# A change to a kernel

A Trainium2 kernel in raw Bass. Each change is traced through the code before it is run; then its result is given, and at the end why.

## The inputs

From the reference program:

~~~python
kernel_name = 'mk_macaron_d2_jaxref_r8_daa5a9'
~~~

The reference program's inputs, by name, type and shape:

~~~text
L0_attn_q: float32 [16, 256, 128]
L0_attn_w_qs: float32 [128, 1024]
L0_attn_w_ks: float32 [128, 1024]
L0_attn_w_vs: float32 [128, 1024]
L0_attn_w_rel_pos_k: float32 [192, 1024]
L0_attn_rel_embed_bias: float32 [1, 8, 1, 128]
L0_attn_rel_pos_bias: float32 [1, 8, 1, 128]
L0_attn_w_out: float32 [1024, 128]
L0_attn_b_out: float32 [128]
L0_ffn_wqkv: float32 [2, 128, 1536]
L0_ffn_q_scale: float32 [2, 64]
L0_ffn_k_scale: float32 [2, 64]
L0_ffn_wo: float32 [2, 512, 128]
L0_ffn_ln_g: float32 [2, 128]
L0_ffn_ln_b: float32 [2, 128]
L0_ffn_w1: float32 [2, 128, 682]
L0_ffn_b1: float32 [2, 682]
L0_ffn_w2: float32 [2, 341, 128]
L0_ffn_b2: float32 [2, 128]
L1_attn_in_w: float32 [128, 512]
L1_attn_in_b: float32 [512]
L1_attn_conv_w: float32 [4, 1, 256]
L1_attn_conv_b: float32 [256]
L1_attn_A: float32 [256, 16]
L1_attn_Dp: float32 [256]
L1_attn_B_w: float32 [256, 16]
L1_attn_B_b: float32 [16]
L1_attn_C_w: float32 [256, 16]
L1_attn_C_b: float32 [16]
L1_attn_dt_w: float32 [256, 256]
L1_attn_dt_b: float32 [256]
L1_attn_out_w: float32 [256, 128]
L1_attn_out_b: float32 [128]
L1_ffn_centroids: float32 [64, 128]
L1_ffn_expert_biases: float32 [64]
L1_ffn_Ws_up: float32 [128, 64]
L1_ffn_Ws_down: float32 [64, 128]
L1_ffn_W_up: float32 [64, 128, 64]
L1_ffn_W_down: float32 [64, 64, 128]
~~~

## The kernel

This version passes the check below. Parts that the changes do not touch are left out, as marked.

~~~python
import math
from contextlib import ExitStack
import numpy as np
import concourse.bass as bass
from concourse import mybir
F32 = mybir.dt.float32
BF16 = mybir.dt.bfloat16
ALU = mybir.AluOpType
ACT = mybir.ActivationFunctionType
AX = mybir.AxisListType.X
BATCH, SEQ, DIM = 16, 256, 128
GROUP_SEQS = 2
TOK = GROUP_SEQS * SEQ
TILES = TOK // 128
GROUPS = BATCH // GROUP_SEQS
DEPTH, LH, LD, WINDOW = 2, 8, 64, 64
INNER = LH * LD
HID = 341
HC = [(c * 128, min(128, HID - c * 128)) for c in range(3)]
AH, AD, REL = 8, 128, 192
EXPERTS, EF, TOP_K = 64, 64, 8
PAIRS = EXPERTS // 2
CH, STATES, CONV = 256, 16, 4
NEG = -3.0e38
class Signal:
    def __init__(self, sem):
        self.sem, self.n = sem, 0
    def mark(self, instruction):
        instruction.then_inc(self.sem, 1)
        self.n += 1
        return self.n
class Chain(Signal):
    def __init__(self, engine, sem):
        super().__init__(sem)
        self.engine = engine
    def link(self, instruction):
        self.engine.wait_ge(self.sem, self.mark(instruction))
class Buffers:
    pass
def allocate(nc, ctx):
    b = Buffers()
    def sb(name, shape, dt=F32):
# ... lines 43 to 49 left out
    b.minus_half = sb("minus_half", [128, 1])
# ... lines 51 to 62 left out
    b.wqkv = sb("wqkv", [128, DEPTH, 3 * INNER])
# ... lines 64 to 91 left out
def shift_rows(nc, b, cols, src):
    v = nc.vector
    first, last = cols.start, cols.stop
    v.tensor_copy(b.xn[0:64, cols], src[0:64, cols])
    v.memset(b.xn[64:128, first:first + 1], 0.0)
    return v.tensor_copy(b.xn[64:128, first + 1:last], src[64:128, first:last - 1])
def keep_busy(nc, b, spare, n):
    for _ in range(n):
        nc.tensor.matmul(bank(b, spare), b.ident_bf[:], b.mask_bf[:, 0:128].unsqueeze(1).broadcast_to([128, 4, 128]), start=True, stop=True)
def bank(b, i, n=1):
    return b.psum[:, i * 512:(i + n) * 512]
def vec(b, name, n=128):
    at = b.vec_at[name]
    return b.vec_cols[0:n, at:at + 1]
class Carve:
    def __init__(self, b):
        self.b, self.at = b, 0
    def __call__(self, columns, dt=F32):
        words = columns if dt == F32 else columns // 2
        piece = self.b.work[:, self.at:self.at + words]
        self.at += words
        assert self.at <= WORK, self.at
        return piece if dt == F32 else piece.bitcast(dt)
def staged(b):
    carve = Carve(b)
    carve.at = WORK - STAGED
    return (carve(2 * 512).rearrange("p (c n) -> p c n", c=2), carve(2 * AH * AD).rearrange("p (c n) -> p c n", c=2),
            carve(DIM)[0:EXPERTS])
def weights(nc, b, A):
    with ExitStack() as ctx:
        sem = lambda name: ctx.enter_context(nc.semaphore(name))
# ... lines 123 to 125 left out
        rope = carve(4 * 2 * LD).rearrange("p (k s d) -> p k s d", k=4, s=2)
        pos, w_rel, centroids = staged(b)
        qk_scale = carve(2 * DEPTH * LD).rearrange("p (k l d) -> p k l d", k=2, l=DEPTH)
        rows_at, vector_loads = [0], []
        def vectors_of(name, source):
            first, n = rows_at[0], source.shape[0]
            for k in range(n):
                b.vec_at[name, k] = first + k
            vector_loads.append((vec_rows[first:first + n, 0:source.shape[1]], source))
# ... lines 135 to 149 left out
        for c, (at, n) in enumerate(HC):
            vectors_of(("b1_value", c), A["L0_ffn_b1"][:, at:at + n])
            vectors_of(("b1_gate", c), A["L0_ffn_b1"][:, HID + at:HID + at + n])
# ... lines 153 to 162 left out
        for l in range(DEPTH):
# ... lines 164 to 168 left out
            for c, (at, n) in enumerate(HC):
                loads += [(b.w2[0:n, l, c], A["L0_ffn_w2"][l, at:at + n, :])]
# ... lines 171 to 188 left out
        with nc.Block() as block:
# ... lines 190 to 197 left out
            def _(pool):
# ... lines 199 to 201 left out
                pool.memset(b.minus_half[:], -0.5)
# ... lines 203 to 211 left out
            def _(dve):
# ... lines 213 to 220 left out
                for l in range(DEPTH):
                    for qk in range(2):
                        sc = qk_scale[:, qk, l]
                        for s in range(2):
                            nc.vector.tensor_tensor(b.rope_w[:, l, 2 * qk, s], rope[:, 2 * qk, s], sc, ALU.mult)
                            nc.vector.tensor_tensor(b.rope_w[:, l, 2 * qk + 1, s, 0:32], rope[:, 2 * qk + 1, s, 0:32], sc[:, 32:64], ALU.mult)
                            nc.vector.tensor_tensor(b.rope_w[:, l, 2 * qk + 1, s, 32:64], rope[:, 2 * qk + 1, s, 32:64], sc[:, 0:32], ALU.mult)
# ... lines 228 to 250 left out
class Norm:
    def __init__(self, nc, b, sem, buffers=None):
# ... lines 253 to 263 left out
    def vector(self, dve, dst, banks, steps=(0, 1)):
        if 1 in steps:
            dve.wait_ge(self.inverse, 1)
            self.nc.vector.tensor_tensor(dst, self.rstd, bank(self.b, banks[0]), ALU.mult).then_inc(self.done, 1)
    def scalar(self, act, banks, steps=(0, 1)):
# ... lines 269 to 272 left out
        if 1 in steps:
            s.preload_act_table_set("natural_log_exp_and_others")
            act.wait_ge(self.variance, 1)
            s.activation(self.rstd, bank(b, banks[1]), ACT.Ln, bias=b.eps[:]).then_inc(self.logged, 1)
            act.wait_ge(self.logged, 1)
            s.activation(self.rstd, self.rstd, ACT.Exp, scale=-0.5).then_inc(self.inverse, 1)
class Semaphores:
    def __init__(self, nc):
        self.nc, self.ctx, self.held = nc, ExitStack(), []
        with nc.semaphore("lowest") as lowest:
            self.first = lowest.num
    def stage(self, prefix):
        def sem(name):
            self.held.append(self.ctx.enter_context(self.nc.semaphore(f"{prefix}_{name}", num=self.first + len(self.held))))
            return self.held[-1]
        return sem
    def clear(self):
        self.nc.all_engine_barrier(sems_to_clear=range(self.first, self.first + len(self.held)))
# ... lines 291 to 333 left out
class Beside:
    def __init__(self, guest):
        self.guest = guest
        self.at = {"tensor": 0, "scalar": 0, "vector": 0, "gpsimd": 0, "sync": 0}
    def steps(self, part, n, upto):
        first = self.at[part]
        last = max(first, upto) if upto else first + n
        last = min(last, self.guest.STEPS) if self.guest else first
        self.at[part] = last
        return range(first, last)
# ... lines 344 to 355 left out
    def sync(self, sp, upto=None):
        for k in self.steps("sync", 0, upto or self.at["vector"]):
# ... lines 358 to 378 left out
class Experts:
# ... lines 380 to 438 left out
    def scalar(self, act, k):
# ... lines 440 to 442 left out
        elif k == 2:
            act.wait_ge(self.chain, 1)
            nc.scalar.activation(self.prob[:], self.aff[:], ACT.Exp, scale=-1.0).then_inc(self.negated, 1)
        elif self.PRELUDE <= k <= self.PRELUDE + PAIRS:
# ... lines 447 to 451 left out
            nc.scalar.activation(self.tanh_h[p % self.turns][0:rows], bank(b, self.ups[p % self.turns])[0:rows], ACT.Tanh, scale=0.5).then_inc(self.tanh, 1)
    def gpsimd(self, pool, k):
        p = k - self.PRELUDE
        if 0 <= p < PAIRS:
# ... lines 456 to 458 left out
            pool.tensor_tensor(h, h, self.weights[p % self.SLOTS], ALU.mult).then_inc(self.gated, 1)
    def load_weights(self, sp, p):
        slot = p % self.SLOTS
        for n in range(2):
            sp.dma_start(self.weights[slot][n * EF:(n + 1) * EF], self.weight_rows[2 * p + n].partition_broadcast(EF)).then_inc(self.spread[slot], 16)
    def sync(self, sp, k):
        p = k - self.PRELUDE + self.SLOTS - 1
        if k == self.PRELUDE - 1:
# ... lines 467 to 469 left out
            for first in range(self.SLOTS - 1):
                self.load_weights(sp, first)
# ... lines 472 to 475 left out
    def vector(self, dve, k):
        nc, b = self.nc, self.b
        v, E = nc.vector, EXPERTS
        spread_out = lambda ap: ap.unsqueeze(2).broadcast_to([128, TILES, E])
        if k < 2:
            self.norm.vector(dve, self.xn, self.norm_banks, steps=(k,))
        elif k == 2:
            self.steps = steps = Chain(dve, self.chain)
            dve.wait_ge(self.affinity, 1)
            steps.link(v.tensor_tensor(self.biased[:], self.aff[:], b.expert_bias[:].unsqueeze(1).broadcast_to([128, TILES, E]), ALU.add))
# ... lines 486 to 488 left out
            for t in range(TILES):
                ins = v.match_replace(self.rest[:, t, :], self.top[:, t, :], self.biased[:, t, :], NEG)
            steps.link(ins)
            steps.link(v.tensor_tensor(self.chosen[:], self.rest[:], self.biased[:], ALU.not_equal))
        elif k == 3:
            steps, prob = self.steps, self.prob
            dve.wait_ge(self.negated, 1)
            steps.link(v.tensor_scalar(prob[:], prob[:], 1.0, None, ALU.add))
            steps.link(v.reciprocal(prob[:], prob[:]))
            steps.link(v.tensor_tensor(prob[:], prob[:], self.chosen[:], ALU.mult))
            steps.link(v.tensor_reduce(self.total, prob[:], AX, ALU.add))
            steps.link(v.tensor_scalar(self.total, self.total, 1e-8, None, ALU.add))
            steps.link(v.reciprocal(self.inverse, self.total))
            v.tensor_tensor(prob[:], prob[:], spread_out(self.inverse), ALU.mult).then_inc(self.routed, 1)
# ... lines 503 to 505 left out
        elif k <= self.PRELUDE + PAIRS:
# ... lines 507 to 511 left out
            v.scalar_tensor_tensor(out=self.gate_h[p % 3][0:rows], in0=self.tanh_h[p % self.turns][0:rows], scalar=1.0,
                                   in1=bank(b, self.ups[p % self.turns])[0:rows], op0=ALU.add, op1=ALU.mult).then_inc(self.silu, 1)
        elif k == self.STEPS - 1:
            dve.wait_ge(self.down, PAIRS + 1)
            v.scalar_tensor_tensor(out=b.x_late[:], in0=bank(b, self.sum_bank), scalar=0.25, in1=b.x_late[:],
                                   op0=ALU.mult, op1=ALU.add).then_inc(self.done, 1)
def first_and_third(nc, b, sems, name, weight_rows, early, late, load=None, transfers=([], None), carry=None, ahead=None, tail=None):
# ... lines 519 to 522 left out
    if early:
        space = FFN_SPACE if name == "third" or late else 0
        assert carve.at <= space
# ... lines 526 to 529 left out
def second(nc, b, sems, scratch, early, late):
    carve = Carve(b)
    beside = Beside(StateSpace(nc, b, sems.stage("ssm"), carve, scratch[1], alone=not early) if late else None)
    if early:
        attn_stage(nc, b, sems.stage("attn"), scratch[0], beside, carve.at)
    beside.rest(nc)
    sems.clear()
class StateSpace:
# ... lines 538 to 540 left out
    C_SLOTS = 5
    STEPS = PRELUDE + SCANS + 2 + 2
    class Tail:
        def __init__(self, nc, b, sem, bank_at):
            self.nc, self.b, self.bank_at = nc, b, bank_at
            self.steps, self.y_ready, self.out, self.added = sem("gate_steps"), sem("gated_ready"), sem("state_out_ready"), sem("state_out_added")
            carve = Carve(b)
            self.gated, self.x_c = (carve(2 * TOK).rearrange("p (c n) -> p c n", c=2) for _ in range(2))
            self.sums = b.pair[:].rearrange("p (c n) -> p c n", c=2)
# ... lines 550 to 554 left out
        def vector(self, dve):
            b, v = self.b, self.nc.vector
            gating = Chain(dve, self.steps)
            for c in range(2):
                gating.link(v.scalar_tensor_tensor(out=self.x_c[:, c], in0=self.x_c[:, c], scalar=vec(b, ("Dp", c)), in1=self.sums[:, c],
                                                   op0=ALU.mult, op1=ALU.add))
                v.tensor_tensor(self.gated[:, c], self.x_c[:, c], self.gated[:, c], ALU.mult).then_inc(self.y_ready, 1)
        def vector_done(self, dve):
            b = self.b
            dve.wait_ge(self.out, 1)
            self.nc.vector.scalar_tensor_tensor(out=b.x_late[:], in0=bank(b, self.bank_at), scalar=vec(b, ("ssm_out_b", 0)), in1=b.x_late[:],
                                                op0=ALU.add, op1=ALU.add).then_inc(self.added, 1)
        def tensor_done(self, pe):
            pe.wait_ge(self.added, 1)
    def __init__(self, nc, b, sem, carve, c_rows, alone):
# ... lines 570 to 578 left out
        self.spread_b, self.decay, self.driven, self.scanned, self.weighted, self.added = (
            sem("b_spread"), sem("decay_ready"), sem("drive_ready"), sem("scanned"), sem("weighted_ready"), sem("state_added"))
# ... lines 581 to 586 left out
        at = 2 * GROUP_SEQS * width
# ... lines 588 to 594 left out
        self.sums = b.pair[:].rearrange("p (c n) -> p c n", c=2)
# ... lines 596 to 599 left out
    def tensor(self, pe, k):
        nc, b = self.nc, self.b
        spread = lambda out, row: nc.tensor.matmul(out, b.fold32_bf[0:96, row:row + 1].broadcast_to([96, 128]), self.parts[0:96], start=True, stop=True)
# ... lines 603 to 634 left out
    def scalar(self, act, k):
# ... lines 636 to 639 left out
        elif k == 2:
            act.wait_ge(self.padded, 1)
            for c in range(2):
                act.wait_ge(self.projected, c + 1)
                nc.scalar.activation(self.z[:, c, :, 1:1 + SEQ], bank(b, self.BANKS[c]).rearrange("p (s n) -> p s n", s=GROUP_SEQS), ACT.Identity,
                                     bias=vec(b, ("in_b", c))).then_inc(self.z_ready, 1)
            for c in range(2):
                act.wait_ge(self.projected, c + 3)
                nc.scalar.activation(self.gate[:, c], bank(b, self.BANKS[2 + c]), ACT.Silu, bias=vec(b, ("in_b", 2 + c))).then_inc(self.gate_ready, 1)
        elif k == 3:
            for c in range(2):
                act.wait_ge(self.conv_ready, c + 1)
                nc.scalar.activation(self.x_c[:, c], self.conv[:, c], ACT.Silu, bias=vec(b, ("conv_b", c))).then_inc(self.x_ready, 1)
        elif k == 4:
# ... lines 654 to 656 left out
            nc.scalar.activation(self.e, self.e, ACT.Exp, scale=-1.0).then_inc(self.exped, 1)
# ... lines 658 to 662 left out
        elif 0 <= j < self.SCANS:
# ... lines 664 to 667 left out
            nc.scalar.activation(self.decays[j % 2], self.dt[:, j % 2], ACT.Exp, scale=b.A[:, j % 2, j // 2:j // 2 + 1]).then_inc(self.decay, 1)
    def load_c(self, queue, n):
        slot = n % self.C_SLOTS
        if n >= self.C_SLOTS:
            queue.wait_ge(self.weighted, n - self.C_SLOTS + 1)
        queue.dma_start(self.c_sb[slot], self.c_rows[n].partition_broadcast(128)).then_inc(self.c_loaded[slot], 16)
# ... lines 674 to 683 left out
    def weight(self, queue, engine, n):
# ... lines 685 to 687 left out
        engine.tensor_tensor(states, states, self.c_sb[n % self.C_SLOTS].unsqueeze(1).broadcast_to([128, 2, TOK]), ALU.mult).then_inc(self.weighted, 1)
    def gpsimd(self, pool, k):
# ... lines 690 to 693 left out
        elif k == 5:
            pool.memset(self.sums, 0.0).then_inc(self.added, 1)
        elif 3 <= j <= self.SCANS + 1 and j % 2 == 1:
# ... lines 697 to 700 left out
            pool.wait_ge(self.added, n + 1)
            pool.tensor_tensor(self.sums, self.sums, self.state_pairs[n % 2], ALU.add).then_inc(self.added, 1)
    def vector(self, dve, k):
# ... lines 704 to 708 left out
        elif k == 3:
            steps = Chain(dve, self.conv_steps)
            for c in range(2):
# ... lines 712 to 714 left out
                steps.link(v.tensor_scalar(dst, self.z[:, c, :, 0:SEQ], tap(0), None, ALU.mult))
                for n in range(1, CONV):
                    ins = v.scalar_tensor_tensor(out=dst, in0=self.z[:, c, :, n:n + SEQ], scalar=tap(n), in1=dst, op0=ALU.mult, op1=ALU.add)
# ... lines 718 to 721 left out
        elif k == 4:
            bc, rest, high, mid, parts = self.bc, self.rest, self.high, self.mid, self.parts
            split = Chain(dve, self.split_steps)
            dve.wait_ge(self.mixed, 1)
            s = slice(0, 2 * STATES)
            split.link(v.tensor_scalar(bc[s], bank(b, self.BANKS[0])[s], vec(b, ("bc_b", 0), 2 * STATES), None, ALU.add))
            split.link(v.tensor_copy(high[s], bc[s]))
            split.link(v.tensor_tensor(rest[s], bc[s], high[s], ALU.subtract))
            split.link(v.tensor_copy(mid[s], rest[s]))
# ... lines 731 to 734 left out
            for c in range(2):
                ins = v.tensor_scalar(self.dt[:, c], bank(b, self.BANKS[1 - c]), vec(b, ("dt_b", c)), None, ALU.add)
            ins.then_inc(self.dt_in, 1)
        elif k == 5:
            softplus = Chain(dve, self.softplus_steps)
            dve.wait_ge(self.exped, 1)
            v.tensor_scalar(self.w, self.e, 1.0, None, ALU.add).then_inc(self.plus_one, 1)
            dve.wait_ge(self.plus_one, 1)
            softplus.link(v.scalar_tensor_tensor(out=self.e, in0=self.w, scalar=-1.0, in1=self.e, op0=ALU.add, op1=ALU.subtract))
            softplus.link(v.scalar_tensor_tensor(out=self.dt, in0=self.dt, scalar=0.0, in1=self.e, op0=ALU.max, op1=ALU.subtract))
            dve.wait_ge(self.logged, 1)
            v.tensor_tensor(self.dt, self.dt, self.u, ALU.add).then_inc(self.dt_ready, 1)
            dve.wait_ge(self.dt_ready, 1)
            v.tensor_tensor(self.u, self.dt, self.x_c, ALU.mult).then_inc(self.u_ready, 1)
        elif 0 <= j <= self.SCANS + 1:
            if j == 0:
                dve.wait_ge(self.u_ready, 1)
            if 1 <= j <= self.SCANS:
# ... lines 753 to 755 left out
                if i >= 4 and i % 2 == 0:
                    dve.wait_ge(self.added, i // 2)
                drive = bank(b, self.BANKS[i % 2])
                for q in range(GROUP_SEQS):
                    at = slice(q * SEQ, (q + 1) * SEQ)
                    ins = v.tensor_tensor_scan(self.states[i % 4][:, at], self.decays[i % 2][:, at], drive[:, at], 0.0, ALU.mult, ALU.add)
                ins.then_inc(self.scanned, 1)
            if j < self.SCANS:
                dve.wait_ge(self.spread_b, j + 1)
                drive = bank(b, self.BANKS[j % 2])
                v.tensor_tensor(drive, self.u[:, j % 2], drive, ALU.mult).then_inc(self.driven, 1)
            if self.alone and j >= 3 and j % 2 == 1:
                self.weight(dve, v, (j - 3) // 2)
        elif k == self.STEPS - 2 and self.alone:
            dve.wait_ge(self.added, 1 + STATES)
            dve.wait_ge(self.gate_ready, 2)
            gated = Chain(dve, self.gate_steps)
            for c in range(2):
                gated.link(v.scalar_tensor_tensor(out=self.conv[:, c], in0=self.x_c[:, c], scalar=vec(b, ("Dp", c)), in1=self.sums[:, c],
                                                  op0=ALU.mult, op1=ALU.add))
                v.tensor_tensor(self.conv[:, c], self.conv[:, c], self.gate[:, c], ALU.mult).then_inc(self.y_ready, 1)
        elif k == self.STEPS - 1 and self.alone:
            dve.wait_ge(self.out, 1)
            v.scalar_tensor_tensor(out=b.x_late[:], in0=bank(b, self.BANKS[0]), scalar=vec(b, ("ssm_out_b", 0)), in1=b.x_late[:], op0=ALU.add, op1=ALU.add)
def attn_stage(nc, b, sem, scratch, beside, space):
    norm = Norm(nc, b, sem)
    after = Norm(nc, b, lambda name: sem(f"after_{name}"), (b.rstd[:], b.rstd[:]))
# ... lines 783 to 786 left out
    s_ready, summed, exped, inverted, normed = (sem("scores_ready"), sem("scores_summed"), sem("scores_exped"),
# ... lines 788 to 790 left out
    carve.at = space
    v_sb = carve(TILES * AH * AD).rearrange("p (t n) -> p t n", t=TILES)
    two = lambda n: [carve(n) for _ in range(2)]
    q_e, q_p, k_t = two(TOK), carve(TOK), two(TOK)
    pos = carve(TILES * SEQ).rearrange("p (t k) -> p t k", t=TILES)
    probs = [t.rearrange("p (t k) -> p t k", t=TILES) for t in two(TILES * SEQ)]
# ... lines 797 to 799 left out
    neg_max, sums, inv = (carve(2 * TILES).rearrange("p (a t) -> p a t", a=2) for _ in range(3))
    half = AH * AD // 2
# ... lines 802 to 806 left out
    def shifted(slot):
        return bass.AP(tensor=scratch.tensor, offset=slot * TILES * 128 * 384 + 127,
                       ap=[[383, 128], [128 * 384, TILES], [1, SEQ]])
    with nc.Block() as block:
        @block.tensor
        def _(pe):
# ... lines 813 to 817 left out
            for n in range(2 * TILES):
                if n >= 4:
                    pe.wait_ge(v_copied, n - 3)
                t, side = n // 2, n % 2
                nc.tensor.matmul(bank(b, n % 4), b.xn[:, t * 128:(t + 1) * 128], b.wv[:, side * half:(side + 1) * half],
# ... lines 823 to 825 left out
            def heads(h):
# ... lines 827 to 843 left out
            def distances(h, tiles):
# ... lines 845 to 847 left out
                for t in tiles:
                    if t == 3:
                        pe.wait_ge(p_copied, TILES * h + 1)
                    first = 128 if t % 2 == 0 else 0
                    nc.tensor.matmul(bank(b, DIST_BANKS[t])[:, 0:384], q_p[:, t * 128:(t + 1) * 128],
                                     b.rel_k[:, h, first:first + 384], start=True, stop=True).then_inc(p_ready, 1)
            def scores(h):
                pe.wait_ge(k_copied, h + 1)
                for s in range(GROUP_SEQS):
                    for t in range(2):
                        at = (2 * s + t) * 128
                        ins = nc.tensor.matmul(bank(b, SCORE_BANKS[s])[:, t * SEQ:(t + 1) * SEQ], q_e[h % 2][:, at:at + 128],
                                               k_t[h % 2][:, s * SEQ:(s + 1) * SEQ], start=True, stop=True)
                    ins.then_inc(s_ready, 1)
# ... lines 862 to 873 left out
            for i in range(ROUNDS):
                if 1 <= i <= AH:
                    scores(i - 1)
# ... lines 877 to 883 left out
                if i >= 2:
                    heads(i - 2)
# ... lines 886 to 896 left out
        def _(sp):
            for h in range(AH):
                slot = h % 2
# ... lines 900 to 902 left out
                sp.dma_start(scratch[slot].rearrange("t p k -> p t k"), dist).then_inc(p_stored, 16)
# ... lines 904 to 906 left out
                sp.dma_start(pos, shifted(slot)).then_inc(p_loaded, 16)
# ... lines 908 to 915 left out
        def _(act):
# ... lines 917 to 920 left out
            for n in range(2 * TILES):
# ... lines 922 to 924 left out
                nc.scalar.copy(v_sb[:, n // 2, n % 2 * half:(n % 2 + 1) * half], bank(b, n % 4)).then_inc(v_copied, 1)
            def queries_keys(h):
# ... lines 927 to 929 left out
                if h >= 2:
                    act.wait_ge(s_ready, GROUP_SEQS * (h - 1))
                scale = AD ** -0.5
                nc.scalar.activation(q_p, bank(b, 6), ACT.Identity, bias=vec(b, ("rel_pos", h)), scale=scale)
                nc.scalar.activation(q_e[h % 2], bank(b, 6), ACT.Identity, bias=vec(b, ("rel_embed", h)), scale=scale).then_inc(q_biased, 1)
# ... lines 935 to 942 left out
            def exps(h):
                for s in range(GROUP_SEQS):
                    act.wait_ge(summed, GROUP_SEQS * h + s + 1)
                    for t in range(2 * s, 2 * s + 2):
                        ins = nc.scalar.activation(probs[h % 2][:, t, :], probs[h % 2][:, t, :], ACT.Exp, scale=-1.0, bias=neg_max[:, h % 2, t:t + 1],
                                                   accum_out=sums[:, h % 2, t:t + 1])
                    ins.then_inc(exped, 1)
            def normalise(h):
                act.wait_ge(inverted, h + 1)
                for s in range(GROUP_SEQS):
                    for t in range(2 * s, 2 * s + 2):
                        ins = nc.scalar.activation(probs[h % 2][:, t, :], probs[h % 2][:, t, :], ACT.Identity, scale=inv[:, h % 2, t:t + 1])
# ... lines 955 to 979 left out
        def _(dve):
# ... lines 981 to 985 left out
            def negated_sums_and_minima(h):
# ... lines 987 to 989 left out
                for s in range(GROUP_SEQS):
                    n = GROUP_SEQS * h + s
                    dve.wait_ge(s_ready, n + 1)
                    for t in range(2 * s, 2 * s + 2):
                        ins = v.tensor_tensor_reduce(probs[h % 2][:, t, :], bank(b, SCORE_BANKS[s])[:, t % 2 * SEQ:(t % 2 + 1) * SEQ],
                                                     pos[:, t, :], -1.0, -NEG, ALU.add, ALU.min, neg_max[:, h % 2, t:t + 1])
# ... lines 996 to 1001 left out
            for i in range(ROUNDS):
# ... lines 1003 to 1008 left out
                if 1 <= i <= AH:
                    dve.wait_ge(exped, GROUP_SEQS * i)
                    v.reciprocal(inv[:, (i - 1) % 2], sums[:, (i - 1) % 2]).then_inc(inverted, 1)
                beside.vector(dve, upto=min(so_far(i, 3), PRELUDE + StateSpace.SCANS + 2))
            dve.wait_ge(projected, AH)
            v.scalar_tensor_tensor(out=b.x[:], in0=bank(b, 3), scalar=vec(b, ("b_out", 0)), in1=b.x[:],
                                   op0=ALU.add, op1=ALU.add).then_inc(x_done, 1)
# ... lines 1016 to 1044 left out
class Ahead:
# ... lines 1046 to 1052 left out
    def entry_tensor(self, pe, now, r):
        nc, b = self.nc, self.b
        if r == 0:
            pe.wait_ge(self.rows_in, 16)
            pe.wait_ge(now.p_copied, 2 * now.GROUPS)
# ... lines 1058 to 1110 left out
    def sync(self, sp):
        if self.dst is not None:
            sp.wait_ge(self.copied, 1)
            sp.dma_start(self.dst[bass.ds(self.g * TOK, TOK), :].rearrange("(t p) d -> p t d", p=128), self.b.rows[:]).then_inc(self.rows_out, 16)
    def sync_done(self, sp):
        if self.dst is not None:
            sp.wait_ge(self.rows_out, 16)
class LocalFfn:
    PASSES = DEPTH * GROUP_SEQS
    GROUPS = 6
    def __init__(self, nc, b, sem, space, carry=None, ahead=None, entered=False, tail=None):
        self.nc, self.b = nc, b
        self.carry, self.ahead, self.entered, self.tail = carry, ahead, entered, tail
        if entered:
            self.restored = sem("stream_restored")
# ... lines 1126 to 1133 stand in the diff
        self.o_copied_a, self.o_copied_v, self.mixed = sem("heads_copied_scalar"), sem("heads_copied_vector"), sem("mixed")
        self.y_ready, self.mixed_shifted, self.centred, self.h_squared = sem("y_ready"), sem("mixed_shifted"), sem("centred"), sem("hidden_squared")
        self.variance, self.logged, self.inverse, self.normed, self.affine = (
            sem("variance_ready"), sem("log_variance_ready"), sem("rstd_ready"), sem("normed"), sem("affine_done"))
        self.hidden, self.gelu, self.gated, self.out, self.y_done = sem("hidden_ready"), sem("gelu_ready"), sem("gated"), sem("down_ready"), sem("pass_done")
        carve = Carve(b)
        carve.at = space
        two = lambda n: [carve(n) for _ in range(2)]
        self.q_t, self.k_t = ([t.rearrange("p (j n) -> p j n", j=4) for t in two(4 * SEQ)] for _ in range(2))
        self.v_sb = [t.rearrange("p (t n) -> p t n", t=2) for t in two(2 * INNER)]
        self.raw, self.cosine, self.sine = two(2 * INNER), two(2 * INNER), two(2 * INNER)
        self.probs_near, self.probs_wide = two(512), two(512)
# ... lines 1146 to 1152 stand in the diff
    @staticmethod
    def mix_banks(i):
        return (4, 5) if i % 2 == 0 else (0, 1)
    def shifted_before(self, i):
        return i + 1 - (GROUP_SEQS if self.entered else 0)
    def project_tensor(self, pe, i, k):
        nc, b = self.nc, self.b
        l, cols = self.where(i)
        i -= self.first
        if k == 0 and self.shifted_before(i) > 0:
            pe.wait_ge(self.rows_shifted, self.shifted_before(i))
        for n in (2 * k, 2 * k + 1):
            out = bank(b, 4 + n % 2)
            if 10 * i + n >= 2:
                pe.wait_ge(self.evicted, 10 * i + n - 1)
            if k < 3:
                t, part = n // 3, n % 3
                at = cols.start + t * 128
                nc.tensor.matmul(out, b.xn[:, at:at + 128], b.wqkv[:, l, part * INNER:(part + 1) * INNER],
                                 start=True, stop=True).then_inc(self.projected, 1)
            else:
                t, part = k - 3, 1 - n % 2
                pe.wait_ge((self.q_rotated, self.k_rotated)[part], 2 * i + t + 1)
                for j in range(4):
                    at = part * INNER + j * 128
                    ins = nc.tensor.transpose(out[:, j * 128:(j + 1) * 128], self.cosine[t][:, at:at + 128], b.ident[:])
                ins.then_inc(self.projected, 1)
    def project_scalar(self, act, i, k):
        s, b = self.nc.scalar, self.b
        odd = i % 2
        i -= self.first
        raw, tile = self.raw, 2 * i
        for n in (2 * k, 2 * k + 1):
            src = bank(b, 4 + n % 2)
            act.wait_ge(self.projected, 10 * i + n + 1)
            if k < 3:
# ... lines 1189 to 1191 left out
                else:
                    if part == 0 and i >= 1:
                        act.wait_ge(self.q_rotated, tile - 1 + t)
                        act.wait_ge(self.k_rotated, tile - 1 + t)
                    s.copy(raw[t][:, part * INNER:(part + 1) * INNER], src).then_inc(self.evicted, 1)
                if part == 1:
                    act.wait_ge(self.evicted, 10 * i + n + 1)
                    s.activation(self.sine[t], raw[t], ACT.Square).then_inc(self.squared, 1)
            else:
                dst = (self.k_t, self.q_t)[n % 2][odd]
                s.copy(dst[:, :, (k - 3) * 128:(k - 2) * 128], src.rearrange("p (j n) -> p j n", j=4)).then_inc(self.evicted, 1)
    def rotary(self, l, t, k):
        v, b = self.nc.vector, self.b
        r8, c8, s8 = (x[t][:, k * INNER:(k + 1) * INNER].rearrange("p (h d) -> p h d", d=LD) for x in (self.raw, self.cosine, self.sine))
        table = lambda n, x0, x1: b.rope_w[:, l, n, t, x0:x1].unsqueeze(1).broadcast_to([128, LH, x1 - x0])
        v.tensor_tensor(c8, r8, table(2 * k, 0, LD), ALU.mult)
        v.tensor_tensor(s8[:, :, 0:32], r8[:, :, 32:64], table(2 * k + 1, 0, 32), ALU.mult)
        return v.tensor_tensor(s8[:, :, 32:64], r8[:, :, 0:32], table(2 * k + 1, 32, 64), ALU.mult)
    def project_vector(self, dve, i, step):
        v = self.nc.vector
        l, t = i // GROUP_SEQS, step // 2
        i -= self.first
        tile, lens = 2 * i + t, self.lens[t]
# ... lines 1215 to 1221 stand in the diff
            v.tensor_scalar(lens, lens, 1e-24, None, ALU.max).then_inc(self.clipped, 1)
            self.rotary(l, t, 0).then_inc(self.split, 1)
        else:
            self.rotary(l, t, 1).then_inc(self.k_split, 1)
            dve.wait_ge(self.k_split, tile + 1)
# ... lines 1227 to 1247 stand in the diff
        keys = SEQ - n if t else 0
        if m == 0:
            if i >= self.first:
                pe.wait_ge(self.evicted, 10 * (i - self.first + 1))
            if i == 2:
                pe.wait_ge(self.y_done, 2)
        if 6 * i + m >= 2:
            pe.wait_ge(self.exped, 6 * i + m)
        mask = b.mask_bf[:, 0:128] if t == 0 else b.mask_bf[:, 128:320]
        for side in range(2):
            nc.tensor.matmul(self.scores(m + side), b.ident_bf[:], mask.unsqueeze(1).broadcast_to([128, len(heads), n]), start=True, stop=False)
        for x, head in enumerate(heads):
            for side in range(2):
                rows = slice(64 * side, 64 * side + 64)
                ins = nc.tensor.matmul(self.scores(m + side)[:, x], self.q_t[i % 2][rows, head // 2, t * 128:(t + 1) * 128],
                                       self.k_t[i % 2][rows, head // 2, keys:keys + n], start=False, stop=x == len(heads) - 1)
                if x == len(heads) - 1:
                    ins.then_inc(self.s_ready, 1)
    def group(self, m):
        if m < 2:
            return 0, range(m, LH, 2), 128
        first = m % 2 + (m - 2) // 2 * 4
        return 1, (first, first + 2), 192
    @staticmethod
    def slot(m):
        return 4 * m if m < 2 else 2 * m - 4
    def scores(self, m):
        _, heads, n = self.group(m)
        return bank(self.b, m % 2)[:, 0:len(heads) * n].rearrange("p (h k) -> p h k", k=n)
# ... lines 1277 to 1287 left out
    def values(self, pe, i, m):
        nc, b = self.nc, self.b
        t, heads, _ = self.group(m)
# ... lines 1291 to 1293 left out
        for n in range(4):
            head, c = heads[n // (1 + t)], n % (1 + t)
            ins = nc.tensor.matmul(bank(b, 3)[:, head * LD:(head + 1) * LD], self.probs_t[m % 2][:, n * 128:(n + 1) * 128],
                                   self.v_sb[i % 2][:, c, head * LD:(head + 1) * LD], start=c == 0, stop=c == t)
        ins.then_inc(self.o_ready, 1)
    def attend_tensor(self, pe, i, r):
        if r == 0:
            self.pair_scores(pe, i, 0)
        else:
            m = r - 1
            if m < self.GROUPS:
                self.turn_probs(pe, i, m)
            if m in (1, 3):
                self.pair_scores(pe, i, m + 1)
            if 1 <= m <= self.GROUPS:
                self.values(pe, i, m - 1)
    def copy_probs(self, queue, copy, i, m):
        group = self.GROUPS * i + m
        queue.wait_ge(self.p_turned, group + 1)
        if group >= 2:
            queue.wait_ge(self.o_ready, group - 1)
        copy(self.probs_t[m % 2], bank(self.b, 2)).then_inc(self.p_copied, 1)
# ... lines 1316 to 1322 stand in the diff
            act.wait_ge(self.p_turned, group - (3 if t else 5))
        out = self.probs_of(m).rearrange("p (h k) -> p h k", h=len(heads))
# ... lines 1325 to 1331 stand in the diff
            if i == 0:
                act.wait_ge(self.zeroed, 1)
            self.exps(act, i, 0)
        elif r <= self.GROUPS:
            m = r - 1
            if m in (0, 2, 4):
                self.exps(act, i, m + 1)
            if i % 2 == 0:
                self.copy_probs(act, self.nc.scalar.copy, i, m)
# ... lines 1341 to 1350 stand in the diff
        dve.wait_ge(self.o_ready, self.GROUPS * i + (2, 6)[t])
        v.reciprocal(sums, sums).then_inc(self.inverted, 1)
        dve.wait_ge(self.inverted, tile + 1)
        if i >= 1:
            dve.wait_ge(self.o_turned, tile - 1)
        v.tensor_tensor(self.heads[:, t].rearrange("p (h d) -> p h d", d=LD), bank(self.b, 3).rearrange("p (h d) -> p h d", d=LD),
                        sums.unsqueeze(2).broadcast_to([128, LH, LD]), ALU.mult).then_inc(self.scaled, 1)
# ... lines 1358 to 1371 stand in the diff
                self.scale_heads(dve, i, 1)
    def mix_tensor(self, pe, i, k):
        nc, b = self.nc, self.b
        l, cols = self.where(i)
        one, two = (bank(b, n) for n in self.mix_banks(i))
        if k == 0:
            if i % 2 == 0:
                pe.wait_ge(self.evicted, 10 * (i - self.first + 2))
            else:
                pe.wait_ge(self.exped, self.GROUPS * (i + 1))
            for t in range(2):
                pe.wait_ge(self.scaled, 2 * i + t + 1)
                for j in range(4):
                    ins = nc.tensor.transpose((one, two)[t][:, j * 128:(j + 1) * 128], self.heads[:, t, j * 128:(j + 1) * 128], b.ident[:])
                ins.then_inc(self.o_turned, 1)
# ... lines 1387 to 1392 left out
        elif k == 2:
            pe.wait_ge(self.mixed_shifted, i + 1)
            nc.tensor.matmul(two[:, 0:SEQ], b.centre_w[:], b.xn[:, cols], start=True, stop=True).then_inc(self.centred, 1)
# ... lines 1396 to 1398 left out
        elif k <= 5:
            pe.wait_ge(self.affine, i + 1)
            for c in ((0, 1), (2,))[k - 4]:
                at, rows = HC[c]
                if c == 2:
                    pe.wait_ge(self.gated, 3 * i + 1)
                for side, first in enumerate((at + HID, at)):
                    ins = nc.tensor.matmul((one, two)[c % 2][0:rows, side * SEQ:(side + 1) * SEQ], b.w1[:, l, first:first + rows], b.sq[:, cols],
                                           start=True, stop=True)
                ins.then_inc(self.hidden, 1)
        else:
            pe.wait_ge(self.gated, 3 * i + 2)
            for c in range(3):
# ... lines 1412 to 1414 left out
                ins = nc.tensor.matmul(two[:, 0:SEQ], b.w2[0:rows, l, c], self.k_t[i % 2][0:rows, c], start=c == 0, stop=c == 2)
            ins.then_inc(self.out, 1)
    def mix_scalar(self, act, i, k):
        s, b = self.nc.scalar, self.b
        l, cols = self.where(i)
        one, two = (bank(b, n) for n in self.mix_banks(i))
# ... lines 1421 to 1423 left out
        elif k == 2:
            act.wait_ge(self.centred, i + 1)
            s.activation(b.sq[:, cols], two[:, 0:SEQ], ACT.Square).then_inc(self.h_squared, 1)
        elif k == 3:
            s.preload_act_table_set("natural_log_exp_and_others")
            act.wait_ge(self.variance, i + 1)
            s.activation(b.rstd[:, cols], one[:, 0:SEQ], ACT.Ln, bias=b.eps[:]).then_inc(self.logged, 1)
            act.wait_ge(self.logged, i + 1)
            s.activation(b.rstd[:, cols], b.rstd[:, cols], ACT.Exp, scale=-0.5).then_inc(self.inverse, 1)
            if i % 2 == 1:
                s.preload_act_table_set("gelu_and_others")
        elif k in (4, 5):
            for c in ((0, 1), (2,))[k - 4]:
                rows = HC[c][1]
                act.wait_ge(self.hidden, 3 * i + c + 1)
                s.activation(self.q_t[i % 2][0:rows, c], (one, two)[c % 2][0:rows, 0:SEQ], ACT.Gelu,
                             bias=vec(b, (("b1_gate", c), l), rows)).then_inc(self.gelu, 1)
    def shift(self, dve, cols, src=None):
        return shift_rows(self.nc, self.b, cols, self.b.y if src is None else src)
    def mix_vector(self, dve, i, k):
        v, b = self.nc.vector, self.b
        l, cols = self.where(i)
        one, two = (bank(b, n) for n in self.mix_banks(i))
        y = b.y[:, cols]
        if k == 0:
            dve.wait_ge(self.o_turned, 2 * i + 2)
            v.tensor_copy(self.o_t[:, :, 128:256], two.rearrange("p (j n) -> p j n", j=4)).then_inc(self.o_copied_v, 1)
        elif k == 1:
# ... lines 1452 to 1456 left out
            v.tensor_tensor(y, y, one[:, 0:SEQ], ALU.add).then_inc(self.y_ready, 1)
            dve.wait_ge(self.y_ready, i + 1)
            self.shift(dve, cols).then_inc(self.mixed_shifted, 1)
        elif k == 3:
            dve.wait_ge(self.inverse, i + 1)
            v.tensor_tensor(b.xn[:, cols], b.rstd[:, cols], two[:, 0:SEQ], ALU.mult).then_inc(self.normed, 1)
            dve.wait_ge(self.normed, i + 1)
            v.tensor_scalar(b.sq[:, cols], b.xn[:, cols], vec(b, ("ln_g", l)), vec(b, ("ln_b", l)), ALU.mult, ALU.add).then_inc(self.affine, 1)
        elif k in (4, 5):
            for c in ((0, 1), (2,))[k - 4]:
                rows = HC[c][1]
                dve.wait_ge(self.gelu, 3 * i + c + 1)
                v.scalar_tensor_tensor(out=self.k_t[i % 2][0:rows, c], in0=(one, two)[c % 2][0:rows, SEQ:2 * SEQ], scalar=vec(b, (("b1_value", c), l), rows),
                                       in1=self.q_t[i % 2][0:rows, c], op0=ALU.add, op1=ALU.mult).then_inc(self.gated, 1)
        elif k == 6:
            dve.wait_ge(self.out, i + 1)
            v.scalar_tensor_tensor(out=y, in0=two[:, 0:SEQ], scalar=vec(b, ("b2", l)), in1=y, op0=ALU.add, op1=ALU.add).then_inc(self.y_done, 1)
# ... lines 1474 to 1476 left out
            else:
                v.scalar_tensor_tensor(out=b.x[:, cols], in0=y, scalar=0.5, in1=b.x[:, cols], op0=ALU.mult, op1=ALU.add)
# ... lines 1479 to 1486 left out
    def due(self, slot, r):
        shares = self.CARRIED if self.carry else self.AHEAD
        n = shares[slot]
        if slot == 0:
            return n.get(r, 0)
        return (r + 1) * n // self.ROUNDS - r * n // self.ROUNDS
    def run(self, beside, transfers):
        due, R, carry, ahead = self.due, range(self.ROUNDS), self.carry, self.ahead
        def project(queue, step, i, r, at):
            if r in at:
                step(queue, i, at[r])
        with self.nc.Block() as block:
# ... lines 1499 to 1579 left out
            def _(pool):
                for wide in self.probs_wide:
                    ins = pool.memset(wide.rearrange("p (h k) -> p h k", h=2)[:, :, 0:64], 0.0)
# ... lines 1583 to 1611 left out
            def _(dve):
                if carry:
                    self.shift(dve, self.where(1)[1], self.b.cent).then_inc(self.rows_shifted, 1)
                    carry.vector(dve)
                else:
                    if not self.entered:
                        for i in range(GROUP_SEQS):
                            self.shift(dve, self.where(i)[1]).then_inc(self.rows_shifted, 1)
# ... lines 1620 to 1667 left out
def build_program(nc, A, out):
    with ExitStack() as ctx:
# ... lines 1670 to 1675 left out
        def first(g, late, store):
            carry = lambda sem: Carry(nc, b, sem, dst if store else None, g - 2)
            first_and_third(nc, b, sems, "first", A["weight_rows"], True, late, carry=carry)
# ... lines 1679 to 1683 left out
        first_and_third(nc, b, sems, "first", A["weight_rows"], True, False, lambda beside: load_tokens(nc, b, sems.stage("load"), src, 0, beside),
                        transfers=(later, later_loaded))
        rest_of_weights(nc, b, sems.stage("rest"), later_loaded, len(later))
        middle_and_third(0, True, False, True)
        first(1, True, False)
        with nc.Fori(1, GROUPS - 1) as g:
            middle_and_third(g, True, True, True)
            first(g + 1, True, True)
        middle_and_third(GROUPS - 1, True, True, False)
        store_tokens(nc, b, sems.stage("store"), dst, GROUPS - 2, True)
        sems.clear()
        first_and_third(nc, b, sems, "first", A["weight_rows"], False, True)
        middle_and_third(GROUPS, False, True, False)
        store_tokens(nc, b, sems.stage("store"), dst, GROUPS - 1, False)
        sems.clear()
def constants():
    f = np.float32
    p = np.arange(128)
    fold32 = (p[:, None] % 32 == np.arange(32)[None, :]).astype(f)
    near = p[:, None] - np.arange(128)[None, :]
    wide = p[:, None] + 64 - np.arange(192)[None, :]
    mask = np.concatenate([np.where((d >= 0) & (d <= WINDOW), 0.0, NEG) for d in (near, wide)], axis=1).astype(f)
    half = np.arange(0, LD, 2, dtype=f)
    inv_freq = (f(1.0) / f(10000.0) ** (half / f(LD))).astype(f)
    t = np.arange(SEQ, dtype=f)
    freqs = np.concatenate([t[:, None] * inv_freq[None, :]] * 2, axis=1).astype(f)
    base = ((half + f(0.4 * LD)) / f(1.4 * LD)).astype(f)
    power = ((t - SEQ // 2) / f(WINDOW // 2)).astype(f)
    scale = np.concatenate([base[None, :] ** power[:, None]] * 2, axis=1).astype(f)
    sign = np.where(np.arange(LD) < LD // 2, -1.0, 1.0).astype(f)
    cos, sin = np.cos(freqs), np.sin(freqs) * sign
    rope = np.stack([cos * scale * 8, sin * scale * 8, cos / scale, sin / scale]).astype(f)
    rope = rope.reshape(4, 2, 128, LD).transpose(2, 0, 1, 3)
    dist = np.arange(-SEQ + 1, SEQ, dtype=np.float64)
    n = REL // 6
    absd = np.abs(dist)[:, None]
    half_life = 2.0 ** np.linspace(3.0, math.log(SEQ) / math.log(2.0), n)
    feat_exp = np.exp(-math.log(2.0) / half_life[None, :] * absd)
    widths = 2.0 ** np.arange(1, n + 1) - 1.0
    feat_cm = (widths[None, :] > absd).astype(np.float64)
    stddev = SEQ / (2.0 * n)
    mean = np.linspace(SEQ / n, float(SEQ), n)[None, :]
    conc, rate = (mean / stddev) ** 2, mean / stddev ** 2
    log_d = np.log(np.maximum(absd, 1e-300))
    log_norm = np.array([[math.lgamma(c) for c in conc[0]]]) - conc * np.log(rate)
    probs = np.where(absd > 0, np.exp((conc - 1.0) * log_d - rate * absd - log_norm), 0.0) + 1e-8
    feat_gamma = probs / probs.max(axis=-1, keepdims=True)
    emb = np.concatenate([feat_exp, feat_cm, feat_gamma], axis=-1)
    emb = np.concatenate([emb, np.sign(dist)[:, None] * emb], axis=-1)
    pos = np.zeros((REL, 2 * SEQ), f)
    pos[:, 0:2 * SEQ - 1] = emb.T
    return {"const_ident": np.eye(128, dtype=f), "const_fold32": fold32, "const_mask": mask,
            "const_rope": np.ascontiguousarray(rope), "const_pos": pos}
def kernel(**inputs):
# ... lines 1738 to 1741 left out
    for name, a in {**inputs, **constants()}.items():
        a = np.ascontiguousarray(a)
# ... lines 1744 to 1752 left out
~~~

## The check

Each version is built for the chip and then run in the instruction-level simulator with its race detector on. The run must end, and the outputs must be finite and agree with the reference within bounds. A version can fail by a data race, a semaphore race, a deadlock, NaN or inf, wrong values, a read of memory that it has not written, or a refusal by the build. The simulator fills memory that was never written with NaN and refuses most reads of bytes that still belong to an earlier tile.

## Change 1, to the kernel above

~~~diff
--- before.py
+++ after.py
@@ -1126,8 +1126,9 @@
         self.first = 1 if carry else 0
         self.rows_shifted, self.projected, self.evicted = sem("rows_shifted"), sem("projected"), sem("projections_evicted")
         self.squared, self.summed, self.clipped, self.inv_norm = sem("qk_squared"), sem("squares_summed"), sem("sums_clipped"), sem("inverse_norms")
-        self.split, self.k_split, self.added, self.k_added, self.q_rotated, self.k_rotated = (
-            sem("query_parts_ready"), sem("key_parts_ready"), sem("query_parts_added"), sem("key_parts_added"), sem("queries_rotated"), sem("keys_rotated"))
+        self.inv_lengths, self.peaked = sem("inverse_query_lengths"), sem("scores_peaked")
+        self.split, self.k_split, self.k_added, self.q_rotated, self.k_rotated = (
+            sem("query_parts_ready"), sem("key_parts_ready"), sem("key_parts_added"), sem("queries_rotated"), sem("keys_rotated"))
         self.zeroed, self.s_ready, self.maxed, self.exped = sem("weights_zeroed"), sem("scores_ready"), sem("scores_maxed"), sem("scores_exped")
         self.p_turned, self.p_copied = sem("probs_turned"), sem("probs_copied")
         self.o_ready, self.inverted, self.scaled, self.o_turned = sem("heads_ready"), sem("sums_inverted"), sem("heads_scaled"), sem("heads_turned")
@@ -1146,7 +1147,7 @@
         self.probs_t = two(512)
         self.heads = carve(2 * INNER).rearrange("p (t n) -> p t n", t=2)
         self.o_t = carve(4 * SEQ).rearrange("p (j n) -> p j n", j=4)
-        self.lens, self.neg_max, self.sums = two(16), two(16), two(16)
+        self.lens, self.neg_max, self.sums, self.inv_q = two(16), two(16), two(16), two(16)
     @staticmethod
     def where(i):
         return i // GROUP_SEQS, slice(i % GROUP_SEQS * SEQ, (i % GROUP_SEQS + 1) * SEQ)
@@ -1215,7 +1216,7 @@
         if step % 2 == 0:
             dve.wait_ge(self.squared, tile + 1)
             if i >= 1:
-                dve.wait_ge(self.q_rotated, tile - 1)
+                dve.wait_ge(self.inv_lengths, tile - 1)
                 dve.wait_ge(self.projected, 10 * (i - 1) + 8 + 2 * t)
             v.tensor_reduce(lens, self.sine[t].rearrange("p (h d) -> p h d", d=LD), AX, ALU.add).then_inc(self.summed, 1)
             dve.wait_ge(self.summed, tile + 1)
@@ -1227,21 +1228,18 @@
             keys = self.cosine[t][:, INNER:2 * INNER]
             v.tensor_tensor(keys, keys, self.sine[t][:, INNER:2 * INNER], ALU.add).then_inc(self.k_added, 1)
             dve.wait_ge(self.k_added, tile + 1)
-            dve.wait_ge(self.inv_norm, 2 * tile + 1)
+            dve.wait_ge(self.inv_norm, tile + 1)
             keys = keys.rearrange("p (h d) -> p h d", d=LD)
             v.tensor_tensor(keys, keys, lens[:, LH:].unsqueeze(2).broadcast_to([128, LH, LD]), ALU.mult).then_inc(self.k_rotated, 1)
     def project_gpsimd(self, pool, i, t):
         b, tile = self.b, 2 * (i - self.first) + t
         lens, queries, sine = self.lens[t], self.cosine[t][:, 0:INNER], self.sine[t]
+        power = b.minus_half[:].broadcast_to([128, LH])
         pool.wait_ge(self.clipped, tile + 1)
-        for half in (lens[:, LH:], lens[:, 0:LH]):
-            pool.tensor_tensor(half, half, b.minus_half[:].broadcast_to([128, LH]), ALU.pow).then_inc(self.inv_norm, 1)
+        pool.tensor_tensor(lens[:, LH:], lens[:, LH:], power, ALU.pow).then_inc(self.inv_norm, 1)
         pool.wait_ge(self.split, tile + 1)
-        pool.tensor_tensor(queries, queries, sine[:, 0:INNER], ALU.add).then_inc(self.added, 1)
-        pool.wait_ge(self.added, tile + 1)
-        pool.wait_ge(self.inv_norm, 2 * tile + 2)
-        queries = queries.rearrange("p (h d) -> p h d", d=LD)
-        pool.tensor_tensor(queries, queries, lens[:, 0:LH].unsqueeze(2).broadcast_to([128, LH, LD]), ALU.mult).then_inc(self.q_rotated, 1)
+        pool.tensor_tensor(queries, queries, sine[:, 0:INNER], ALU.add).then_inc(self.q_rotated, 1)
+        pool.tensor_tensor(self.inv_q[i % 2][:, t * LH:(t + 1) * LH], lens[:, 0:LH], power, ALU.pow).then_inc(self.inv_lengths, 1)
     def pair_scores(self, pe, i, m):
         nc, b = self.nc, self.b
         t, heads, n = self.group(m)
@@ -1316,7 +1314,7 @@
     def exps(self, act, i, m):
         t, heads, n = self.group(m)
         group = self.GROUPS * i + m
-        act.wait_ge(self.maxed, group + 1)
+        act.wait_ge(self.maxed, group // 2 + 1)
         if t and m >= 4:
             act.wait_ge(self.p_turned, group - 1)
         elif i >= 1:
@@ -1325,7 +1323,7 @@
         for x, head in enumerate(heads):
             at, slot = 8 * t + head, 8 * t + self.slot(m) + x
             ins = self.nc.scalar.activation(out[:, x, -n:] if t else out[:, x], self.scores(m)[:, x], ACT.Exp,
-                                            bias=self.neg_max[i % 2][:, slot:slot + 1], accum_out=self.sums[i % 2][:, at:at + 1])
+                                            scale=self.inv_q[i % 2][:, at:at + 1], bias=self.neg_max[i % 2][:, slot:slot + 1], accum_out=self.sums[i % 2][:, at:at + 1])
         ins.then_inc(self.exped, 1)
     def attend_scalar(self, act, i, r):
         if r == 0:
@@ -1341,10 +1339,18 @@
             if m in (1, 3):
                 self.exps(act, i, m + 1)
     def maxima(self, dve, i, m):
-        t, heads, n = self.group(m)
-        at = 8 * t + self.slot(m)
-        dve.wait_ge(self.s_ready, self.GROUPS * i + m + 1)
-        self.nc.vector.tensor_reduce(self.neg_max[i % 2][:, at:at + len(heads)], self.scores(m), AX, ALU.max, negate=True).then_inc(self.maxed, 1)
+        v, half = self.nc.vector, self.GROUPS * i // 2 + m // 2
+        at, n = (8 if m else 0) + self.slot(m), len(self.group(m)[1])
+        for side in range(2):
+            dve.wait_ge(self.s_ready, self.GROUPS * i + m + side + 1)
+            ins = v.tensor_reduce(self.neg_max[i % 2][:, at + side * n:at + (side + 1) * n], self.scores(m + side), AX, ALU.max, negate=True)
+        ins.then_inc(self.peaked, 1)
+        dve.wait_ge(self.peaked, half + 1)
+        if i >= self.first:
+            dve.wait_ge(self.inv_lengths, 2 * (i - self.first) + (2 if m else 1))
+        maxima, lengths = (x[i % 2][:, at:at + 2 * n] for x in (self.neg_max, self.inv_q))
+        v.tensor_tensor(maxima.rearrange("p (s x) -> p s x", s=2), maxima.rearrange("p (s x) -> p s x", s=2),
+                        lengths.rearrange("p (x s) -> p s x", s=2), ALU.mult).then_inc(self.maxed, 1)
     def scale_heads(self, dve, i, t):
         v, tile = self.nc.vector, 2 * i + t
         sums = self.sums[i % 2][:, 8 * t:8 * t + 8]
@@ -1358,14 +1364,12 @@
     def attend_vector(self, dve, i, r):
         if r == 0:
             self.maxima(dve, i, 0)
-            self.maxima(dve, i, 1)
         else:
             m = r - 1
             if i % 2 == 1 and m < self.GROUPS:
                 self.copy_probs(dve, self.nc.vector.tensor_copy, i, m)
             if m in (1, 3):
                 self.maxima(dve, i, m + 1)
-                self.maxima(dve, i, m + 2)
             if m == 2:
                 self.scale_heads(dve, i, 0)
             if m == self.GROUPS:
~~~

### Trace

1. Hunks in order.
   - `__init__` sems: `added` goes, `inv_lengths` and `peaked` come (net one more).
   - Buffers: `inv_q = two(16)`, 32 more fp32 words per partition.
   - `project_vector`: the `lens` rewrite now waits on `inv_lengths`; the key side waits `inv_norm` at `tile + 1`.
   - `project_gpsimd`: the query multiply goes; the query power goes to `inv_q[i % 2]`; `q_rotated` moves to the add.
   - `exps`: waits `maxed` at `group // 2 + 1`, adds `scale=self.inv_q[...]`.
   - `maxima`: handles a pair of groups (banks 0 and 1), then multiplies `neg_max` by `inv_q`.
   - `attend_vector`: the second `maxima` calls go.

2. Arithmetic. Old scores came from queries already scaled by 1/|q|. Now a score s is unscaled and Exp receives `inv*s + inv*(-max s)`. The scale is positive (a power of a value clipped at 1e-24), so the row maximum is the same element. Queries lie on score partitions and `inv_q` is held per token partition, with token tile t in columns `t*LH:(t+1)*LH`. `exps` reads column `8*t + head`, which matches.

3. Could the mask overflow? NEG is -3e38 and gets multiplied by `inv_q`. Above about 1.13 the ACTIVATE's inner affine gives -inf. The Trainium skill's ScalarE page gives Exp of -inf as 0, measured, so the masked weight written is 0 as before. Distance 0 is unmasked in both masks, so each row maximum is an ordinary score and `neg_max` stays finite. No inf is stored by these lines.

4. Column order in `maxima`.
   - m=0: `at`=0, n=4. Sides write columns 0:4 (heads 0,2,4,6) and 4:8 (heads 1,3,5,7). `lengths` viewed as `(x s) -> s x` gives 2x+s: 0,2,4,6 then 1,3,5,7. Equal.
   - m=2: `at`=8, n=2, heads (0,2) and (1,3), lengths 8:12, giving 8,10 then 9,11. Equal.
   - m=4: `at`=12, heads (4,6) and (5,7), lengths 12:16. Equal.
   - `exps` reads `8*t + slot(m) + x`: m=3 gives 8+2+x, the second side of m=2; m=5 gives 14+x. Both agree.

5. Counts of `maxed` and `peaked`. `half = 6*i//2 + m//2` = 3i+0, 3i+1, 3i+2 for m=0,2,4. Each pair adds one to each semaphore. `exps` for groups 6i..6i+5 waits 3i+1, 3i+1, 3i+2, 3i+2, 3i+3, 3i+3. At i=3, m=5: group 23, wait 12; the total is 4 passes × 3 = 12. The first reduce carries no increment; the second's increment stands for both because the PSUM page says VectorE's queue is strict FIFO and each next DVE op is held until the pipe drains; `peaked` then supplies the wait that the VectorE page demands for a same-engine read after write.

6. `inv_norm`: the Pool now increments it once per tile. `dve.wait_ge(self.inv_norm, tile + 1)` at tile 0 asks for 1, and at tile 7 asks for 8. That increment sits on the key power, exactly what the key multiply reads.

7. Removed waits in `project_gpsimd`: `added` and `inv_norm` at `2*tile + 2` guarded the multiply that is gone. The add still follows `split`. The query power reads `lens[:, 0:LH]`, written by the clip, and `clipped` is awaited at the top. Its source columns are disjoint from the key power's, so no Pool-to-Pool dependency exists, across cores or otherwise.

8. Who protects `lens` from the next pass's `tensor_reduce`? The tile with the same t one pass earlier is `tile - 2`, and its query power brings `inv_lengths` to `tile - 1`. The wait is exactly that. The key power precedes it on the Pool and was also awaited by the DVE through `inv_norm`.

9. `q_rotated` fires earlier than the query power now. Its users are the PE transpose, which reads `cosine`, and `project_scalar`, which rewrites `raw`, with `sine` rewritten next. The add is the last Pool reader of both query halves. The later power touches neither, so those waits still cover what they guard.

10. Is `inv_q[i % 2]` rewritten while pass i still reads it? Pass i+2's power follows `clipped`, which follows `squared` from an ACT Square. `q_t` has the same two-slot rotation, and `pair_scores` waits for all evictions of its own pass, so a pass's projection comes ahead of its attention; how far ahead projection may run depends on its placement in `run`. The exact `run` placement is left out; if projection i+2 accompanies attention i+1, pass i's `exps` precede the Square on ACT's FIFO queue, and `maxima` of pass i precede the clip on DVE's.

11. RAW on `inv_q`. `maxima` waits `inv_lengths` at `2*(i-first)+1` for m=0 (tile t=0) and +2 for m=2,4 (tile t=1). At first=0, i=3, m=4 the value is 8 out of 8. `exps` gets the order through `maxed`.

12. The carry case, first=1, i=0, has no wait. Who wrote `inv_q[0]`? Pass 0 was projected before this block; the lines doing it are in left-out `Ahead`/`run` code. If they call `project_gpsimd` with an even index, slot 0 is filled, and a barrier separates the blocks; `carve.at = space` with FFN_SPACE for "third" and for "first" with `late` gives the same address. The guard `i >= self.first` mirrors the one in `pair_scores`. The left-out lines decide whether that writer exists; nothing printed contradicts it.

13. Deadlock? `maxima(i, 0)` needs both `s_ready` of the pair, and `pair_scores(i, m)` produces both sides without a wait between them. For m=2 the PE waits `exped` 6i+2; ACT does `exps(0)` at r=0 and `exps(1)` at r=1, both with `maxed` at 3i+1. No cycle forms. The Pool's `inv_lengths` comes directly after its add with no new wait.

14. PSUM: reading bank 0 after the first `s_ready` while PE writes bank 1 touches different banks. ACT's `exps` waits until both reduces end. PE's next pair waits for both `exped`, hence after the DVE reads.

15. Legality: SBUF `[128,1]` scale and bias are allowed pointer operands; the DVE multiply has both inputs from partition 0. A [128,8] Pool power uses SBUF only. Space grows 128 bytes per partition and semaphores by one per `LocalFfn`; the totals cannot be formed from the visible lines.

16. Weighing: no printed line yields a fault. The riskiest new access is the `inv_q` read in `maxima` and `exps`, closed by `dve.wait_ge(self.inv_lengths, ...)` and the `maxed` wait; the residue is the carried pass 0 and the unseen totals. The forecast is a pass.

Verdict before the run: it passes the check (chance of passing: 82 in 100).

### Result

The version produced NaN or inf.

~~~text
NonfiniteError: dt.float32@psum_set+640:[[4096, 128], [1, 128]]_scaled_and_biased has 127 nonfinite elements, 0.775146484375%
~~~

## Trying a fix

The message names an operand after scale and bias. `psum_set+640` is 512 + 128: bank 1, second 128 columns, so group m=1, head 3, in `exps`. Its 127 nonfinite values fit row 0 of the near mask, which leaves only key 0; 127 of 16384 is 0.775%. The added `scale=self.inv_q[...]` multiplies the mask, -3e38, by 1/|q|; above about 1.13 that leaves fp32. Step 3 computed this -inf and let it pass, but the check refuses it before Exp. The mask must stay finite after scaling and still give Exp zero. The clip at 1e-24 bounds the scale by 1e12, so -1e20 reaches at most 1e32 in magnitude. Changing the mask alone keeps the new scaling; the other printed uses of `NEG` are never multiplied by `inv_q`.

~~~diff
--- before.py
+++ after.py
@@ -1707,5 +1707,5 @@
     near = p[:, None] - np.arange(128)[None, :]
     wide = p[:, None] + 64 - np.arange(192)[None, :]
-    mask = np.concatenate([np.where((d >= 0) & (d <= WINDOW), 0.0, NEG) for d in (near, wide)], axis=1).astype(f)
+    mask = np.concatenate([np.where((d >= 0) & (d <= WINDOW), 0.0, -1.0e20) for d in (near, wide)], axis=1).astype(f)
     half = np.arange(0, LD, 2, dtype=f)
     inv_freq = (f(1.0) / f(10000.0) ** (half / f(LD))).astype(f)
~~~

The product of mask and scale now stays finite for every scale up to 1e12, and a masked exponent stays far below Exp's underflow for any query length short of about 1e18, so masked weights remain zero. Row maxima still come from unmasked keys. No count or space changes. What remains is a fault that the first stop hid, chiefly who writes `inv_q` for the carried pass 0, on left-out lines; that is judged likely sound. Chance of passing: 88 in 100.

The patched version passed the check.

The pass confirms that the overflowing mask product was the fault stopping this check, and that no second one was hidden behind it in this run; the patched version was not run on a chip. The patch cures the overflow over the whole range that the clip allows, adds no order and gives up no part of the change. That the carried pass 0 was "judged likely sound" was a guess at left-out lines; the pass agrees with it.

## Why change 1 failed

The deciding rule is the check's: a version fails by "NaN or inf", and the simulator applies that to the affine that ACTIVATE computes before its function, not only to stored outputs. Before the change, `exps` gave Exp no `scale` argument, so `NEG` met only a factor of one and the bias, and stayed finite. On a chip, the Trainium skill's ScalarE page gives Exp of -inf as 0, measured, so there the masked weight would be 0 as before.

The trace in hindsight. Step 3 found the overflow, "Above about 1.13 the ACTIVATE's inner affine gives -inf", and then closed it with "No inf is stored by these lines". The chip's result for Exp was used to answer a question about the check, whose list of failures says "NaN or inf" without limiting it to stored values. The step never asked how large `inv_q` gets: nothing printed holds it under that limit, and `shift_rows` gives the first token a half-zeroed input. Step 16 then dropped the point from its weighing.

Step 5 also overstates: it says each next DVE op is held until the pipe drains, but the VectorE page says an op that is not held starts earlier. Strict FIFO and the `peaked` wait carry that step instead. Its counts, 3 `maxed` per pass and 12 in all, recount correctly.

To carry over. When a normalising factor moves from an operand into the `scale` of an ACTIVATE, multiply the additive mask by the factor's largest possible value and compare with the fp32 limit. Treat an inf in that affine as a failure of this check even where the function maps it to 0.
